# A change to a kernel

A Trainium2 kernel in Tile. Each change is traced through the code before it is run; then its result is given, and at the end why.

## The inputs

From the reference program:

~~~python
kernel_name = 'mk_conv_preact_d4_conv_nchw256_f1c7cb'
~~~

The reference program's inputs, by name, type and shape:

~~~text
x: float32 [4, 256, 56, 56]
L0_conv_reduce_w: float32 [64, 256]
L0_conv_reduce_b: float32 [64]
L0_conv_span_w: float32 [784, 64]
L0_conv_span_b: float32 [784]
L1_conv_w1: float32 [256, 256, 3, 3]
L1_conv_g1: float32 [256]
L1_conv_b1: float32 [256]
L1_conv_rm1: float32 [256]
L1_conv_rv1: float32 [256]
L1_conv_w2: float32 [256, 256, 3, 3]
L1_conv_g2: float32 [256]
L1_conv_b2: float32 [256]
L1_conv_rm2: float32 [256]
L1_conv_rv2: float32 [256]
L2_conv_w1: float32 [64, 256]
L2_conv_bn1_gamma: float32 [64]
L2_conv_bn1_beta: float32 [64]
L2_conv_bn1_mean: float32 [64]
L2_conv_bn1_var: float32 [64]
L2_conv_w2: float32 [784, 64]
L2_conv_b2: float32 [784]
L2_conv_bn2_gamma: float32 [256]
L2_conv_bn2_beta: float32 [256]
L2_conv_bn2_mean: float32 [256]
L2_conv_bn2_var: float32 [256]
L3_conv_W: float32 [256, 256]
L3_conv_b: float32 [256]
~~~

## The kernel

This version passes the check below. Parts that the changes do not touch are left out, as marked.

~~~python
from contextlib import ExitStack
import numpy as np
import concourse.bass as bass
import concourse.tile as tile
from concourse import mybir
from concourse._compat import with_exitstack
from concourse.masks import make_identity
F32 = mybir.dt.float32
AF = mybir.ActivationFunctionType
ALU = mybir.AluOpType
PSUM = bass.MemoryType.PSUM
DRAM = bass.MemoryType.DRAM
P = 128
B, C, H, W = 4, 256, 56, 56
NB = C // P
HW = H * W
PAD = 3
HP, WP = H + 2 * PAD, W + 2 * PAD
R = 64
G, GC = 16, 16
GB = P // GC
KK = 7
CR = 8
NCHUNK = H // CR
GN_EPS = 1e-5
BN_EPS = 1e-5
TY, TX = 3, 8
QY, QX = TY + KK - 1, TX + KK - 1
Q = QY * QX
NTY, NTX = -(-H // TY), W // TX
# ... lines 31 to 41 left out
WT, WPOS = W // 4, 6
CV_ROWS = 20
C1_ROWS = [(0, 20), (20, 38), (38, 56)]
C2_ROWS = [(0, 16), (16, 36), (36, 56)]
ST_ROWS = 4
(L1_G1, L1_B1, L1_M1, L1_V1, L1_G2, L1_B2, L1_M2, L1_V2, L2_G, L2_B, L2_M, L2_V, L3_B) = range(13)
(L0_RB, L2_G1, L2_B1, L2_M1, L2_V1) = range(5)
def run(g):
    for _ in g:
        pass
# ... lines 52 to 71 left out
):
    nc = tc.nc
    const = ctx.enter_context(tc.tile_pool(name="const", bufs=1))
    small = ctx.enter_context(tc.tile_pool(name="small", bufs=3))
# ... lines 76 to 113 left out
    bn = {}
    def batch_norms():
# ... lines 116 to 124 left out
        s1, t1 = bn_fold("bn1", by_channel, L1_G1, L1_B1, L1_M1, L1_V1, NB)
        s2, t2 = bn_fold("bn2", by_channel, L1_G2, L1_B2, L1_M2, L1_V2, NB)
# ... lines 127 to 133 left out
        bn.update(par=par_of, s1=s1, t1=t1, s2=s2, t2=t2, s3=s3, t3=t3, s4=s4_of, t4=t4)
    norm_sb = const.tile([P, 4, B, 2, NB], F32, name="norm_sb")
    norms = [[[norm_sb[:, i, b, k, :] for k in range(2)] for b in range(B)] for i in range(4)]
    def new_sums(n, pool, bufs=2):
        return pool.tile([P, n, 6], F32, name="st", bufs=bufs)
    def norm_steps(st, one_bank, layer, b, cb):
        rstd, shift = (t[:, cb : cb + 1] for t in norms[layer][b])
        mv = small.tile([P, 2], F32, name="mv")
        nc.vector.bn_aggr(mv, st)
        yield
        ps = one_bank()
        nc.tensor.matmul(ps[:, 0:1], gavg_sb, mv[:, 0:1], start=True, stop=True)
        yield
        gm = small.tile([P, 1], F32, name="gm")
        nc.vector.tensor_copy(gm, ps[:, 0:1])
        d = small.tile([P, 1], F32, name="d")
        nc.vector.tensor_sub(d, mv[:, 0:1], gm)
        nc.vector.tensor_mul(d, d, d)
        nc.vector.tensor_add(d, d, mv[:, 1:2])
        yield
        ps = one_bank()
        nc.tensor.matmul(ps[:, 0:1], gavg_sb, d, start=True, stop=True)
        yield
        rsqrt_eps(rstd, ps[:, 0:1], GN_EPS)
        yield
        nc.vector.scalar_tensor_tensor(shift, gm, -1.0, rstd, ALU.mult, ALU.mult)
        yield
    def mark():
        return len(nc.cur_bb.bb.instructions)
    def in_order(since):
        last = {}
        for i in nc.cur_bb.bb.instructions[since:]:
            if i.engine in last:
                tc.add_manual_dep(
                    i,
                    last[i.engine].name,
                    mybir.DependencyInfo(mybir.DependencyClass.NoSync, mybir.DependencyReason.DATA),
                    reason="program order",
                )
            last[i.engine] = i
    def field(t):
        return t[:, ZF : ZF + KK * QX].rearrange("p (y x) -> p y x", x=QX)[:, :, :KK]
    def involution_layer(layer, xin, xout, red, span, sb):
        with ExitStack() as es:
            wpool = es.enter_context(tc.tile_pool(name="iw", bufs=1))
            big = es.enter_context(tc.tile_pool(name="ibig", bufs=1))
            work = es.enter_context(tc.tile_pool(name="iwork", bufs=2))
            banks = es.enter_context(tc.tile_pool(name="banks", bufs=4, space=PSUM))
            def two_banks():
                return banks.tile([P, 2, 512], F32, name="ps")
            def one_bank():
                return two_banks()[:, 0, :]
            xs_of = {}
            def load(b, cb, parts=1):
                t = big.tile([P, HW], F32, name="xs", bufs=3)
                xs_of[b, cb] = t
                n = NCHUNK // parts
                for j in range(0, NCHUNK, n):
                    at = slice(j * CR * W, min(j + n, NCHUNK) * CR * W)
                    nc.sync.dma_start(t[:, at], xin[b][cb][:, at])
# ... lines 194 to 200 left out
            def make_tables(z_sb, zb_sb, span, sb, scratch, eng):
# ... lines 202 to 229 left out
                pair = two_banks()
# ... lines 231 to 246 left out
            def sums(b, cb):
# ... lines 248 to 252 left out
            sums_of = {}
            units = [(b, cb) for b in range(B) for cb in range(NB)]
            columns = [(b, cb, tx) for b, cb in units for tx in range(NTX)]
# ... lines 256 to 258 left out
            def next_strip():
# ... lines 260 to 262 left out
                rstd, shift = (t[:, cb : cb + 1] for t in norms[layer][b])
                st = strip_sb
                strips.append(st)
                lo, hi = max(0, tx * TX - PAD), min(W, tx * TX + TX + PAD)
                at = lo - (tx * TX - PAD)
# ... lines 268 to 280 left out
            def next_windows():
# ... lines 282 to 286 left out
                ps = two_banks().rearrange("p i n -> p (i n)")
# ... lines 288 to 291 left out
                for j in range(1, TY):
                    cut = TY * QX * j
                    at = window(j)
                    nc.sync.dma_start(xw[: Q - cut, at : at + n, :], xw[cut:Q, 0:n, :])
                    eng = nc.sync if layer == 2 or j == 1 else nc.gpsimd
                    eng.dma_start(xw[Q - cut : Q, at : at + n, :], xw[:cut, 1 : 1 + n, :])
            h_of = {}
            def bottleneck(b):
                rstd, shift = norms[layer][b]
# ... lines 301 to 307 left out
                ps = one_bank()
# ... lines 309 to 322 left out
                for j in range(NH):
                    rows = min(ROWS_H, H - j * ROWS_H)
                    ps = one_bank()
# ... lines 326 to 342 left out
            def tap_matrices(b, cb, hooks):
                hp = h_of[b]
                kt = big.tile([Q, GB, TP // PB, NT, PB], F32, name="kt")
                for n in range(GB // 2 * TP // PB):
                    gp, pb = divmod(n, TP // PB)
                    ps = two_banks()
# ... lines 349 to 360 left out
                    if n % 4 == 1:
                        for i in range(2):
                            for k in range(PB):
                                nc.scalar.activation(
# ... lines 365 to 367 left out
                                    bias=zb_sb[:, cb * GB + g0 + i, p0 + k : p0 + k + 1],
# ... lines 369 to 381 left out
            def apply(b, cb, kt, tx, xw):
                img = xs_of[b, cb].rearrange("p (h w) -> p h w", w=W)
                y0 = 0
                for ng, tys, nty, rows in O_PARTS:
                    pair = two_banks()
# ... lines 387 to 403 left out
                    part = un.rearrange("p (i n) -> p i n", i=nb)
# ... lines 405 to 433 left out
            def gx_tile():
                return work.tile([P, CR * W], F32, name="gx", bufs=3)
# ... lines 436 to 439 left out
                    xs_of[None] = big.tile([P, HW], F32, name="xs", bufs=3)
                return xs_of[None][:, at : at + n]
            def channel_mean(b, cb):
                xs = xs_of[b, cb]
                rstd, shift = norms[3][b]
                if cb == 0:
                    first_of[b] = small.tile([P, NB], F32, name="first")
# ... lines 447 to 460 left out
                ps = one_bank()
                pair = two_banks()
                for j in range(4):
                    at = slice(32 * j, 32 * j + 32)
                    nc.tensor.matmul(ps[at, 0:1], by[1], one, start=True, stop=True)
                for j in range(NCHUNK):
                    at = slice(32 * (j % 4), 32 * (j % 4) + 32)
                    nc.tensor.matmul(
                        pair[at, j // 4, : CR * W], by[0], xs[:, j * CR * W : (j + 1) * CR * W], start=True, stop=True
                    )
                add = small.tile([P, 1], F32, name="add")
                nc.vector.tensor_copy(add, ps[:, 0:1])
                for k in range(2):
                    n = min(4, NCHUNK - 4 * k)
                    ms = dead(b, cb, (2 * cb + k) * CR * W, CR * W)
                    nc.scalar.activation(
                        ms[: 32 * n], pair[: 32 * n, k, : CR * W], AF.Identity, bias=add[: 32 * n]
                    )
                    nc.sync.dma_start(m_dram[b][cb][4 * k : 4 * k + n], ms[0 : 32 * n : 32])
                nc.sync.dma_start(m2_of[cb], m_dram[b][cb].rearrange("j (r w) -> (j r) w", w=W))
                yield
            def gate_factors(b):
                w3_sb = [dead(b, 1, 4 * CR * W + ci * C, C) for ci in range(NB)]
                for ci in range(NB):
                    nc.sync.dma_start(w3_sb[ci], w3[ci * P : (ci + 1) * P])
                cf = small.tile([P, NB], F32, name="cf")
                cf_of[b] = cf
                yield
                for co in range(NB):
                    ps = one_bank()
                    for ci in range(NB):
                        nc.tensor.matmul(
                            ps[:, 0:1],
                            w3_sb[ci][:, co * P : (co + 1) * P],
                            first_of[b][:, ci : ci + 1],
                            start=(ci == 0),
                            stop=(ci == NB - 1),
                        )
                    nc.scalar.activation(
                        cf[:, co : co + 1], ps[:, 0:1], AF.Sigmoid, bias=cp[:, co, L3_B : L3_B + 1]
                    )
                yield
                ps = one_bank()
                for i in range(2):
                    at = slice(i * R, i * R + W)
                    for cb in range(NB):
                        nc.tensor.matmul(
                            ps[at, :H],
                            m2_of[cb],
                            cs_sb[:, i * H : (i + 1) * H],
# ... lines 511 to 513 left out
                yield
                for i in range(2):
                    at = slice(i * R, i * R + W)
                    nc.vector.tensor_copy(half[at], ps[at, :H])
                yield
                ps = one_bank()
                nc.tensor.matmul(ps[:H, :W], half, cs2_sb, start=True, stop=True)
                scale = small.tile([P, NB], F32, name="gscale")
                bias = small.tile([P, NB], F32, name="gbias")
                nc.vector.tensor_mul(scale, cf, norms[3][b][0])
                nc.vector.tensor_scalar_add(scale, scale, 1.0)
                nc.vector.tensor_mul(bias, cf, norms[3][b][1])
                gate_of[b] = scale, bias
                yield
                sf = small.tile([H, W], F32, name="sf", bufs=1)
                nc.vector.tensor_copy(sf, ps[:H, :W])
                nc.sync.dma_start(sf_dram[b].rearrange("j (r w) -> (j r) w", w=W), sf)
                yield
            sf_of, gate_of = {}, {}
            def gate_chunk(b, j, cb):
                rstd, shift = norms[3][b]
                at = slice(j * CR * W, (j + 1) * CR * W)
                if cb == 0:
                    sf_of[b] = work.tile([P, CR * W], F32, name="sfb", bufs=2)
                    nc.gpsimd.dma_start(sf_of[b], sf_dram[b][j : j + 1].to_broadcast([P, CR * W]))
                sf = sf_of[b]
                xs = gx_tile()
                nc.gpsimd.dma_start(xs, xout[b][cb][:, at])
                yield
                xn = work.tile([P, CR * W], F32, name="gn", bufs=1)
                nc.gpsimd.tensor_scalar(
                    xn, xs, rstd[:, cb : cb + 1], shift[:, cb : cb + 1], ALU.mult, ALU.add
                )
                scale, bias = (t[:, cb : cb + 1] for t in gate_of[b])
                nc.gpsimd.tensor_scalar(xs, xs, scale, bias, ALU.mult, ALU.add)
                nc.gpsimd.tensor_tensor(xn, xn, sf, ALU.mult)
                nc.gpsimd.tensor_tensor(xs, xs, xn, ALU.add)
                nc.gpsimd.dma_start(ov[b, cb][:, at], xs)
                yield
            def last_gates(b):
                rstd, shift = norms[3][b]
                for j in range(NCHUNK):
                    at = slice(j * CR * W, (j + 1) * CR * W)
                    sf = one_bank()[:, : CR * W]
# ... lines 558 to 566 left out
                    for cb in range(NB):
                        xs = xs_of[b, cb][:, at]
                        xn = gx_tile()
                        nc.scalar.activation(
                            xn, xs, AF.Identity, bias=shift[:, cb : cb + 1], scale=rstd[:, cb : cb + 1]
                        )
                        nc.vector.scalar_tensor_tensor(xn, sf, cf_of[b][:, cb : cb + 1], xn, ALU.add, ALU.mult)
                        eng = nc.vector if cb == 1 else nc.gpsimd
                        eng.tensor_tensor(xs, xs, xn, ALU.add)
                        (nc.sync if cb == 1 else nc.gpsimd).dma_start(ov[b, cb][:, at], xs)
            def step(g):
                return lambda: next(g, None)
            def place(hooks, g, at):
                for n in at:
                    hooks.setdefault(n, []).append(step(g))
            def norm_of(layer, b, cb, st):
                return norm_steps(st, one_bank, layer, b, cb)
            hooks0 = {}
            if layer == 0:
                for cb in range(NB):
                    run(sums(0, cb))
                    run(norm_of(0, 0, cb, sums_of[0, cb]))
                scratch = big.tile([P, HW], F32, name="xs", bufs=3)
                run(bottleneck(0))
                run(make_tables(z_sb, zb_sb, span, sb, scratch, nc.scalar))
                batch_norms()
                n0 = NB * KK * KK * GB + KK * KK + ZN
                z2 = scratch[:, n0 : n0 + G // 2 * ZN].rearrange("p (g z) -> p g z", g=G // 2)
                n0 += G // 2 * ZN
                zb2 = scratch[:Q, n0 : n0 + G * TP].rearrange("p (g t) -> p g t", g=G)
                tables2 = make_tables(z2, zb2, span2, sb2, scratch, nc.sync)
# ... lines 598 to 600 left out
                since = mark()
                place(hooks0, tables2, (3, 14, 21))
                hooks0.setdefault(22, []).append(save)
            else:
                since = mark()
                nc.scalar.dma_start(z_sb, z2_dram)
                nc.scalar.dma_start(zb_sb, zb2_dram)
                run(bottleneck(0))
            next_strip()
            for i in range(NXW):
                hooks0.setdefault(2 + 5 * i, []).extend((next_windows, next_strip))
            def last_column(sums):
                return lambda: sums(NTX - 1)
            def load_step(b, cb):
                return lambda: load(b, cb)
            chunks, begun = [], [0, 0]
            def advance(i):
                def go():
                    if begun[i] < len(chunks):
                        next(chunks[begun[i]], None)
# ... lines 621 to 624 left out
            for u, (b, cb) in enumerate(units):
                hooks = hooks0 if u == 0 else {}
                if prev is not None:
                    pb, pc, st, last_sums = prev
                    hooks.setdefault(1, []).append(last_column(last_sums))
                    place(hooks, norm_of(layer + 1, pb, pc, st), (2, 6, 7, 11, 12, 13))
                    if layer == 2:
                        place(hooks, channel_mean(pb, pc), (13, 17))
                        if pc == 1:
                            place(hooks, gate_factors(pb), (17, 24, 27, 28, 30, 31))
                    if layer == 2 and cb == 1 and b > 0:
                        for n in (16, 22, 28):
                            hooks.setdefault(n, []).extend((next_gate, next_load))
                if b + 1 < B:
                    n = (23 if u == 0 else 16) if layer == 0 else (26, 21)[cb]
                    hooks.setdefault(n, []).append(load_step(b + 1, cb))
                if layer == 0 and cb == 1 and b + 1 < B:
                    place(hooks, norm_of(0, b + 1, 0, sums_of[b + 1, 0]), (15, 19, 20, 24, 25, 26))
                kt = tap_matrices(b, cb, hooks)
                early = [[] for _ in range(NTX)]
                late = [[] for _ in range(NTX)]
                if b + 1 < B:
                    if layer == 0:
                        g = sums(b + 1, cb)
                        if cb == 0:
                            for tx in range(NTX):
                                late[tx].append(step(g))
                        else:
                            late[0] += [step(g)] * 4
                            late[1] += [step(g)] * 4
                            def norm_last():
                                yield from norm_of(0, b + 1, 1, sums_of[b + 1, 1])
                            g = norm_last()
                            late[1].append(step(g))
                            late[2] += [step(g)] * 2
                            late[3] += [step(g)] * 3
                            g = bottleneck(b + 1)
                            late[3].append(step(g))
                            late[4] += [step(g)] * 4
                            late[5] += [step(g)] * 3
                            early[6] += [step(g)] * 2
                    elif cb == 1:
                        g = bottleneck(b + 1)
                        late[0].append(step(g))
                        late[1] += [step(g)] * 2
                        for tx in range(2, 6):
                            late[tx].append(step(g))
                        early[6] += [step(g)] * 2
# ... lines 673 to 675 left out
                        late[1] += [next_load, next_load]
                    for tx in range(2, NTX) if cb == 0 else range(NTX - 1):
                        late[tx] += [next_gate, next_load]
                st = new_sums(NTX, work, 3)
                img = xs_of[b, cb].rearrange("p (h w) -> p h w", w=W)
                def column_sums(tx, st=st, img=img):
                    nc.vector.bn_stats(st[:, tx, :], img[:, :, tx * TX : (tx + 1) * TX])
                for tx in range(NTX):
                    for f in early[tx]:
                        f()
                    apply(b, cb, kt, tx, xws[u * NTX + tx])
                    next_windows()
                    next_strip()
                    if tx > 0:
                        column_sums(tx - 1)
                    for f in late[tx]:
                        f()
                if layer == 0 or b + 1 < B:
                    (nc.gpsimd if layer == 0 else nc.sync).dma_start(xout[b][cb], xs_of[b, cb])
                prev = b, cb, st, column_sums
            b, cb, st, last_sums = prev
            last_sums(NTX - 1)
            run(norm_of(layer + 1, b, cb, st))
            if layer == 2:
                factors = gate_factors(b)
                run(channel_mean(b, cb))
                for _ in range(4):
                    next(factors)
                last_gates(b)
            in_order(since)
    def conv_layer(xin, xout):
# ... lines 707 to 742 stand in the diff
            ph2 = wpool.tile([P, 4, NB, H + 2, WT + 1], F32, name="ph2")
            nc.gpsimd.memset(ph2[:, 0, :, :, 0:1], 0.0)
            nc.gpsimd.memset(ph2[:, 1, :, :, WT : WT + 1], 0.0)
# ... lines 746 to 902 stand in the diff
def _layout(inputs):
    f = {k: np.asarray(v) for k, v in inputs.items()}
    def span(w):
        w = w.reshape(NB, GB, KK * KK, R).transpose(0, 3, 2, 1)
        return w.reshape(NB * R, KK * KK, GB)
    def span_bias(b):
        return np.repeat(b.reshape(G, KK * KK), GC, axis=0)
    def conv(w):
        return w.transpose(1, 2, 3, 0).reshape(C, 9, C)
    cpar = [f[f"L1_conv_{n}"] for n in ("g1", "b1", "rm1", "rv1", "g2", "b2", "rm2", "rv2")]
    cpar += [f[f"L2_conv_bn2_{n}"] for n in ("gamma", "beta", "mean", "var")]
    cpar += [f["L3_conv_b"]]
    rpar = [f["L0_conv_reduce_b"]]
    rpar += [f[f"L2_conv_bn1_{n}"] for n in ("gamma", "beta", "mean", "var")]
    n = np.arange(H)
    angle = 2.0 * np.pi * ((n[:, None] * n[None, :]) % H) / H
    cos, sin = np.cos(angle), np.sin(angle)
    cs2 = np.zeros((P, W))
    cs2[:W] = cos
    cs2[R : R + W] = -sin
    arrays = {
        "x": f["x"],
        "red0": f["L0_conv_reduce_w"].T,
        "red2": f["L2_conv_w1"].T,
        "span0": span(f["L0_conv_span_w"]),
        "span2": span(f["L2_conv_w2"]),
        "sb0": span_bias(f["L0_conv_span_b"]),
        "sb2": span_bias(f["L2_conv_b2"]),
        "wc1": conv(f["L1_conv_w1"]),
        "wc2": conv(f["L1_conv_w2"]),
# ... lines 933 to 939 left out
    return {k: np.ascontiguousarray(v) for k, v in arrays.items()}
def kernel(**inputs):
    import concourse.bacc as _bacc
    from concourse.bass_utils import run_bass_kernel_spmd as _run
    nc = _bacc.Bacc("TRN2", target_bir_lowering=False, num_devices=1)
    arrays, args = {}, []
    for name, a in _layout(inputs).items():
        arrays[f"in_{name}_dram"] = a
        args.append(
            nc.dram_tensor(f"in_{name}_dram", a.shape, mybir.dt.from_np(a.dtype), kind="ExternalInput").ap()
        )
    args.append(nc.dram_tensor("out_0_dram", (B, C, H, W), F32, kind="ExternalOutput").ap())
# ... lines 952 to 955 left out
~~~

## The check

Each version is built for the chip and then run in the instruction-level simulator with its race detector on. The run must end, and the outputs must be finite and agree with the reference within bounds. A version can fail by a data race, a semaphore race, a deadlock, NaN or inf, wrong values, a read of memory that it has not written, or a refusal by the build. The simulator fills memory that was never written with NaN and refuses most reads of bytes that still belong to an earlier tile. Tile gives a tile its slot at its first write; tiles of one tag take their slots in the order in which the code first writes them, while other ready work may be reordered; a deadlock over slots is found when the kernel is built.

## Change 1, to the kernel above

~~~diff
--- before.py
+++ after.py
@@ -707,36 +707,44 @@
         with ExitStack() as es:
             wpool = es.enter_context(tc.tile_pool(name="cw", bufs=1))
             work = es.enter_context(tc.tile_pool(name="cwork", bufs=2))
-            mm_ps = es.enter_context(tc.tile_pool(name="cmm_ps", bufs=6, space=PSUM))
-            gn_ps = es.enter_context(tc.tile_pool(name="cgn_ps", bufs=2, space=PSUM))
+            mm_ps = es.enter_context(tc.tile_pool(name="cmm_ps", bufs=8, space=PSUM))
             def one_bank():
-                return gn_ps.tile([P, 512], F32, name="gn")
-            xb_of = {}
-            def load(b):
-                xb_of[b] = work.tile([P, NB, HW], F32, name="xb", bufs=1)
-                y0 = 0
-                for _, y1 in C1_ROWS:
-                    y1 = min(H, y1 + 1)
-                    for cb in range(NB):
-                        nc.sync.dma_start(xb_of[b][:, cb, y0 * W : y1 * W], xin[b][cb][:, y0 * W : y1 * W])
-                    y0 = y1
-            u_sb = [wpool.tile([P, NB, 3, WPOS, C], F32, name=f"u{i}_sb") for i in range(2)]
-            def weights(i):
-                u, wc = u_sb[i], (wc1, wc2)[i]
+                return mm_ps.tile([P, 512], F32, name="mm")
+            tt, stt = nc.vector.tensor_tensor, nc.vector.scalar_tensor_tensor
+            ptt = nc.gpsimd.tensor_tensor
+            u1_sb = wpool.tile([P, NB, 4, WPOS, C], F32, name="u1_sb")
+            u2_sb = wpool.tile([P, NB, 3, WPOS, C], F32, name="u2_sb")
+            def new_xr():
+                return work.tile([P, CV_ROWS * W], F32, name="xr")
+            def row_weights(u, wc):
+                ws = []
                 for ci in range(NB):
                     w = wc[ci * P : (ci + 1) * P].rearrange("c (y x) n -> c y x n", y=3)
-                    w1 = work.tile([P, 3, C], F32, name="w1")
-                    nc.scalar.dma_start(u[:, ci, :, 0, :], w[:, :, 0, :])
-                    nc.scalar.dma_start(u[:, ci, :, 5, :], w[:, :, 2, :])
+                    w1 = new_xr()[:, : 3 * C].rearrange("p (y n) -> p y n", y=3)
+                    nc.scalar.dma_start(u[:, ci, :3, 0, :], w[:, :, 0, :])
+                    nc.scalar.dma_start(u[:, ci, :3, 5, :], w[:, :, 2, :])
                     nc.scalar.dma_start(w1, w[:, :, 1, :])
-                    w0, w2 = u[:, ci, :, 0, :], u[:, ci, :, 5, :]
-                    u1, u2, u3, u4 = (u[:, ci, :, k, :] for k in range(1, 5))
-                    nc.vector.tensor_tensor(u2, w0, w2, ALU.add)
-                    nc.vector.tensor_tensor(u1, u2, w1, ALU.add)
-                    nc.vector.tensor_tensor(u2, u2, w1, ALU.subtract)
-                    nc.vector.scalar_tensor_tensor(u4, w2, 4.0, w0, ALU.mult, ALU.add)
-                    nc.vector.scalar_tensor_tensor(u3, w1, 2.0, u4, ALU.mult, ALU.add)
-                    nc.vector.scalar_tensor_tensor(u4, w1, -2.0, u4, ALU.mult, ALU.add)
+                    ws.append((w1, *(u[:, ci, :3, k, :] for k in range(WPOS))))
+                yield
+                for w1, w0, u1, u2, u3, u4, w2 in ws:
+                    tt(u2, w0, w2, ALU.add)
+                    tt(u1, u2, w1, ALU.add)
+                    tt(u2, u2, w1, ALU.subtract)
+                    yield
+                for w1, w0, u1, u2, u3, u4, w2 in ws:
+                    stt(u4, w2, 4.0, w0, ALU.mult, ALU.add)
+                    stt(u3, w1, 2.0, u4, ALU.mult, ALU.add)
+                    stt(u4, w1, -2.0, u4, ALU.mult, ALU.add)
+                    yield
+            def y_tile(k):
+                return work.tile([P, NB * CV_ROWS * WT], F32, name=f"y{k}", bufs=1)
+            def column_weights(ci, ks, eng, scratch):
+                at = slice(ks[0], ks[1] + 1, ks[1] - ks[0])
+                w0, w1, w2, w3_ = (u1_sb[:, ci, y, at, :] for y in range(4))
+                s = y_tile(scratch)[:, : 2 * C].rearrange("p (k n) -> p k n", k=2)
+                eng.tensor_tensor(s, w0, w2, ALU.add)
+                eng.tensor_tensor(w3_, s, w1, ALU.subtract)
+                eng.tensor_tensor(w1, s, w1, ALU.add)
             ph1 = wpool.tile([P, 4, CV_ROWS + 2, WT + 1], F32, name="ph1")
             nc.gpsimd.memset(ph1[:, 0, :, 0:1], 0.0)
             nc.gpsimd.memset(ph1[:, 1, :, WT : WT + 1], 0.0)
@@ -746,157 +754,362 @@
             for j in range(4):
                 for y in (0, H + 1):
                     nc.gpsimd.memset(ph2[:, j, :, y, :], 0.0)
-            norm_of = {}
-            def norm(b):
+            scale_of = {}
+            def scales(b):
                 rstd, shift = norms[1][b]
-                shift2 = small.tile([P, NB], F32, name="shift2")
-                nc.vector.tensor_add(shift2, shift, bn["t2"])
-                norm_of[b] = rstd, shift, shift2
+                t = small.tile([P, 3, NB], F32, name="cscale")
+                nc.vector.tensor_add(t[:, 0, :], shift, bn["t2"])
+                nc.vector.reciprocal(t[:, 1, :], rstd)
+                nc.vector.tensor_mul(t[:, 1, :], t[:, 1, :], bn["s2"])
+                nc.vector.tensor_scalar_mul(t[:, 2, :], t[:, 1, :], 1.0 / 6)
+                scale_of[b] = t
+            s1_6 = wpool.tile([P, NB], F32, name="s1_6")
+            nc.vector.tensor_scalar_mul(s1_6, bn["s1"], 1.0 / 6)
+            n_chunks = 3 * B
+            xb_of, v_of, v2_of, xr_of = {}, {}, {}, {}
+            def rows1(i):
+                y0, y1 = C1_ROWS[i % 3]
+                return y0, y1, max(0, y0 - 1), min(H, y1 + 1)
+            def load(i, ci):
+                _, _, lo, hi = rows1(i)
+                xb = work.tile([P, (CV_ROWS + 2) * W], F32, name="xb", bufs=1)
+                xb_of[i, ci] = xb
+                nc.sync.dma_start(xb[:, : (hi - lo) * W], xin[i // 3][ci][:, lo * W : hi * W])
+            def load_residual(i, co):
+                y0, y1 = C2_ROWS[i % 3]
+                xr = new_xr()
+                xr_of[i, co] = xr
+                nc.sync.dma_start(xr[:, : (y1 - y0) * W], xin[i // 3][co][:, y0 * W : y1 * W])
+            def phases(i, ci):
+                y0, y1, lo, hi = rows1(i)
+                n, r0 = y1 - y0 + 2, lo - (y0 - 1)
+                rstd, shift = norms[1][i // 3]
+                if y0 == 0:
+                    nc.vector.memset(ph1[:, :, 0, :], 0.0)
+                if y1 == H:
+                    nc.vector.memset(ph1[:, :, n - 1, :], 0.0)
+                xr = xb_of[i, ci][:, : (hi - lo) * W].rearrange("p (r t j) -> p j r t", t=WT, j=4)
+                for j in range(4):
+                    q, t0 = (j + 1) % 4, (j + 1) // 4
+                    nc.scalar.activation(
+                        ph1[:, q, r0 : r0 + hi - lo, t0 : t0 + WT],
+                        xr[:, j],
+                        AF.Identity,
+                        bias=shift[:, ci : ci + 1],
+                        scale=rstd[:, ci : ci + 1],
+                    )
+                    yield
             def transform(v, ci, ph, n):
                 d = [ph[:, j, :, :WT] for j in range(4)] + [ph[:, j, :, 1:] for j in range(2)]
                 vs = [v[:, k, ci, : n * WT].rearrange("p (r t) -> p r t", t=WT) for k in range(WPOS)]
+                ptt(vs[0], d[0], d[2], ALU.subtract)
+                ptt(vs[5], d[5], d[3], ALU.subtract)
+                yield
                 tmp = [work.tile([P, CV_ROWS + 2, WT], F32, name=f"d{k}", bufs=1) for k in range(3)]
                 a, c, e = (t[:, :n] for t in tmp)
-                tt, stt = nc.vector.tensor_tensor, nc.vector.scalar_tensor_tensor
                 stt(a, d[2], -4.0, d[4], ALU.mult, ALU.add)
+                yield
                 stt(c, d[1], -4.0, d[3], ALU.mult, ALU.add)
+                yield
                 tt(vs[1], a, c, ALU.add)
+                yield
                 tt(vs[2], a, c, ALU.subtract)
+                yield
                 tt(c, d[4], d[2], ALU.subtract)
+                yield
                 tt(e, d[3], d[1], ALU.subtract)
+                yield
                 stt(vs[3], e, 2.0, c, ALU.mult, ALU.add)
+                yield
                 stt(vs[4], e, -2.0, c, ALU.mult, ALU.add)
-                tt(a, d[0], d[2], ALU.subtract)
-                stt(vs[0], c, 0.25, a, ALU.mult, ALU.add)
-                tt(a, d[5], d[3], ALU.subtract)
-                stt(vs[5], e, -4.0, a, ALU.mult, ALU.add)
-            def new_v():
-                return work.tile([P, WPOS, NB, (CV_ROWS + 2) * WT], F32, name="v")
-            def input1(b, i):
-                y0, y1 = C1_ROWS[i]
+                yield
+                stt(vs[0], c, 0.25, vs[0], ALU.mult, ALU.add)
+                yield
+                stt(vs[5], e, -4.0, vs[5], ALU.mult, ALU.add)
+                yield
+            def new_v(key):
+                v_of[key] = work.tile([P, WPOS, NB, (CV_ROWS + 2) * WT], F32, name="v")
+                return v_of[key]
+            def input1(i, ci):
+                y0, y1, _, _ = rows1(i)
                 n = y1 - y0 + 2
-                lo, hi = max(0, y0 - 1), min(H, y1 + 1)
-                rstd, shift, _ = norm_of[b]
-                v = new_v()
+                v = new_v((1, i)) if ci == 0 else v_of[1, i]
+                yield from transform(v, ci, ph1[:, :, :n, :], n)
+            def input2(i, ci):
+                y0, y1 = C2_ROWS[i % 3]
+                v = new_v((2, i)) if ci == 0 else v_of[2, i]
+                yield from transform(v, ci, ph2[:, :, ci, y0 : y1 + 2, :], y1 - y0 + 2)
+            def columns(i, k):
+                y0, y1, _, _ = rows1(i)
+                m = (y1 - y0) // 2
+                v = v_of[1, i][:, k]
+                top, bottom = (
+                    v[:, :, r * WT : (r + 2 * m) * WT].rearrange("p c (r e t) -> p c e r t", e=2, t=WT) for r in (0, 2)
+                )
+                d = [top[:, :, 0], top[:, :, 1], bottom[:, :, 0], bottom[:, :, 1]]
+                for pair in (((1, 2, ALU.add), (2, 1, ALU.subtract)), ((0, 2, ALU.subtract), (1, 3, ALU.subtract))):
+                    t = work.tile([P, 2 * NB, CV_ROWS // 2 * WT], F32, name="v2", bufs=5)
+                    v2_of.setdefault((i, k), []).append(t)
+                    for e, (p, q, op) in enumerate(pair):
+                        o = t[:, e * NB : (e + 1) * NB, : m * WT].rearrange("p c (r t) -> p c r t", t=WT)
+                        ptt(o, d[p], d[q], op)
+            KS = (1, 2, 3, 4, 0, 5)
+            def run_all(items, n):
+                for _ in range(min(n, len(items))):
+                    items.pop(0)()
+            def conv1(i, after, tail):
+                y0, y1, _, _ = rows1(i)
+                n = y1 - y0
+                m = n // 2 * WT
+                mi = {k: y_tile(t) for k, t in ((1, 0), (2, 1), (3, 2), (4, 3), (0, 4), (5, 5))}
+                mi = {k: t[:, : NB * n * WT] for k, t in mi.items()}
+                a, b = (y_tile(t)[:, : NB * n * WT] for t in (6, 7))
+                for s, k in enumerate(KS):
+                    (va, vb) = v2_of[i, k]
+                    banks = []
+                    for v2, e, y in ((va, 0, 1), (va, 1, 3), (vb, 0, 0), (vb, 1, 2)):
+                        ps = one_bank()
+                        banks.append(ps[:, : NB * m])
+                        for co in range(NB):
+                            for ci in range(NB):
+                                nc.tensor.matmul(
+                                    ps[:, co * m : (co + 1) * m],
+                                    u1_sb[:, ci, y, k, co * P : (co + 1) * P],
+                                    v2[:, e * NB + ci, :m],
+                                    start=(ci == 0),
+                                    stop=(ci == NB - 1),
+                                )
+                    m1, m2, m0, m3 = banks
+                    h = work.tile([P, NB * CV_ROWS // 2 * WT], F32, name="h")[:, : NB * m]
+                    nc.scalar.copy(h, m1)
+                    o = mi[k].rearrange("p (r e t) -> p e r t", e=2, t=WT)
+                    by_row_ = lambda t: t.rearrange("p (r t) -> p r t", t=WT)
+                    tt(o[:, 0], by_row_(h), by_row_(m2), ALU.add)
+                    tt(h, h, m2, ALU.subtract)
+                    run_all(after[2 * s], 99)
+                    stt(o[:, 0], o[:, 0], 0.5, by_row_(m0), ALU.mult, ALU.add)
+                    stt(o[:, 1], by_row_(h), 0.5, by_row_(m3), ALU.mult, ALU.subtract)
+                    if s + 2 < WPOS:
+                        columns(i, KS[s + 2])
+                    if s == 1:
+                        ptt(a, mi[1], mi[2], ALU.add)
+                    if s == 2:
+                        tt(mi[1], mi[2], mi[1], ALU.subtract)
+                    if s == 3:
+                        ptt(b, mi[3], mi[4], ALU.add)
+                    if s == 4:
+                        tt(mi[3], mi[3], mi[4], ALU.subtract)
+                        stt(mi[0], a, -1.0 / 6, mi[0], ALU.mult, ALU.add)
+                        stt(mi[0], b, 1.0 / 24, mi[0], ALU.mult, ALU.add)
+                        ptt(b, b, a, ALU.subtract)
+                    run_all(after[2 * s + 1], 99)
+                def outputs(*js):
+                    for j in js:
+                        y = (mi[0], mi[3], b, mi[5])[j].rearrange("p (c r t) -> p c r t", c=NB, t=WT)
+                        s1 = s1_6 if j in (1, 2) else bn["s1"]
+                        q, t0 = (j + 1) % 4, (j + 1) // 4
+                        for co in range(NB):
+                            nc.scalar.activation(
+                                ph2[:, q, co, y0 + 1 : y1 + 1, t0 : t0 + WT],
+                                y[:, co],
+                                AF.Relu,
+                                bias=bn["t1"][:, co : co + 1],
+                                scale=s1[:, co : co + 1],
+                            )
+                def first():
+                    stt(mi[5], mi[1], 1.0 / 6, mi[5], ALU.mult, ALU.add)
+                    outputs(0)
+                def second():
+                    stt(mi[5], mi[3], 1.0 / 3, mi[5], ALU.mult, ALU.add)
+                    stt(mi[3], mi[3], 0.5, mi[1], ALU.mult, ALU.add)
+                    outputs(2, 3)
+                tail += [first, second, lambda: outputs(1)]
+            def conv2(i, after, sums, tail):
+                y0, y1 = C2_ROWS[i % 3]
+                n = y1 - y0
+                m = n * WT
+                bb = i // 3
+                rstd, sc = norms[1][bb][0], scale_of[bb]
+                v = v_of[2, i]
+                tiles = {}
+                def part(k, co):
+                    if k not in tiles:
+                        tiles[k] = y_tile({"q": 1, "p": 0, "t": 3, "r": 2, "ya": 4, "yd": 5}[k])
+                    return tiles[k][:, co * m : (co + 1) * m]
+                for co in range(NB):
+                    x = xr_of[i, co][:, : n * W]
+                    xj = x.rearrange("p (r t j) -> p j r t", t=WT, j=4)
+                    def residual(y, j, x=xj, co=co):
+                        s = sc[:, 2 if j in (1, 2) else 1, co : co + 1]
+                        y = y.rearrange("p (r t) -> p r t", t=WT)
+                        stt(y, y, s, x[:, j], ALU.mult, ALU.add)
+                    def rectified(y, j, co=co):
+                        nc.scalar.activation(
+                            rj[:, j],
+                            y.rearrange("p (r t) -> p r t", t=WT),
+                            AF.Relu,
+                            bias=sc[:, 0, co : co + 1],
+                            scale=rstd[:, co : co + 1],
+                        )
+                    for s, k in enumerate(KS):
+                        ps = one_bank()[:, :m]
+                        j = 0
+                        for ci in range(NB):
+                            for dy in range(3):
+                                nc.tensor.matmul(
+                                    ps,
+                                    u2_sb[:, ci, dy, k, co * P : (co + 1) * P],
+                                    v[:, k, ci, dy * WT : dy * WT + m],
+                                    start=(j == 0),
+                                    stop=(j == NB * 3 - 1),
+                                )
+                                j += 1
+                        if s == 0:
+                            q = part("q", co)
+                            nc.scalar.copy(q, ps)
+                        elif s == 1:
+                            p = part("p", co)
+                            tt(p, q, ps, ALU.add)
+                            tt(q, ps, q, ALU.subtract)
+                        elif s == 2:
+                            t = part("t", co)
+                            nc.scalar.copy(t, ps)
+                        elif s == 3:
+                            r = part("r", co)
+                            tt(r, t, ps, ALU.add)
+                            tt(t, t, ps, ALU.subtract)
+                        elif s == 4:
+                            res = work.tile([P, CV_ROWS * W], F32, name="res", bufs=1)[:, : n * W]
+                            rj = res.rearrange("p (r t j) -> p j r t", t=WT, j=4)
+                            ya = part("ya", co)
+                            stt(ya, p, -1.0 / 6, ps, ALU.mult, ALU.add)
+                            stt(ya, r, 1.0 / 24, ya, ALU.mult, ALU.add)
+                            residual(ya, 0)
+                            rectified(ya, 0)
+                            tt(r, r, p, ALU.subtract)
+                            residual(r, 2)
+                            rectified(r, 2)
+                        else:
+                            yd = part("yd", co)
+                            stt(yd, q, 1.0 / 6, ps, ALU.mult, ALU.add)
+                            stt(yd, t, 1.0 / 3, yd, ALU.mult, ALU.add)
+                            residual(yd, 3)
+                            rectified(yd, 3)
+                            stt(t, t, 0.5, q, ALU.mult, ALU.add)
+                            residual(t, 1)
+                            rectified(t, 1)
+                        run_all(after[WPOS * co + s], 99)
+                    def finish(x=x, res=res, co=co):
+                        ptt(x, x, res, ALU.add)
+                        nc.gpsimd.dma_start(xout[bb][co][:, y0 * W : y1 * W], x)
+                    def stats(ks, x=x, co=co):
+                        for k in ks:
+                            at = (k * ST_ROWS - y0) * W
+                            nc.vector.bn_stats(sums[co][:, k, :], x[:, at : at + ST_ROWS * W])
+                    ks = list(range(y0 // ST_ROWS, y1 // ST_ROWS))
+                    rest = [finish, lambda f=stats, ks=ks: f(ks[:2]), lambda f=stats, ks=ks: f(ks[2:])]
+                    if co == 0:
+                        for at, f in zip((6, 9, 10), rest):
+                            after[at].append(f)
+                    else:
+                        tail += rest
+            def step(g):
+                return lambda: next(g, None)
+            def place(after, g, at):
+                for k in at:
+                    after[k].append(step(g))
+            order = [(1, 0)]
+            for i in range(1, n_chunks):
+                order += [(1, i), (2, i - 1)]
+            order.append((2, n_chunks - 1))
+            sums_of = {}
+            load(0, 0)
+            weights1, weights2 = row_weights(u1_sb, wc1), row_weights(u2_sb, wc2)
+            next(weights1)
+            run(phases(0, 0))
+            load(0, 1)
+            run(input1(0, 0))
+            next(weights1)
+            column_weights(0, (1, 2), nc.gpsimd, 0)
+            run(phases(0, 1))
+            load(1, 0)
+            run(input1(0, 1))
+            next(weights1)
+            column_weights(1, (1, 2), nc.gpsimd, 1)
+            scales(0)
+            for k in KS[:2]:
+                columns(0, k)
+            run(weights1)
+            for k, (ks, eng) in enumerate((((3, 4), nc.vector), ((0, 5), nc.gpsimd))):
                 for ci in range(NB):
-                    if y0 == 0:
-                        nc.gpsimd.memset(ph1[:, :, 0, :], 0.0)
-                    if y1 == H:
-                        nc.gpsimd.memset(ph1[:, :, n - 1, :], 0.0)
-                    xr = xb_of[b][:, ci, lo * W : hi * W].rearrange("p (r t j) -> p j r t", t=WT, j=4)
-                    r0 = lo - (y0 - 1)
-                    for j in range(4):
-                        q, t0 = (j + 1) % 4, (j + 1) // 4
-                        nc.scalar.activation(
-                            ph1[:, q, r0 : r0 + hi - lo, t0 : t0 + WT],
-                            xr[:, j],
-                            AF.Identity,
-                            bias=shift[:, ci : ci + 1],
-                            scale=rstd[:, ci : ci + 1],
-                        )
-                    transform(v, ci, ph1[:, :, :n, :], n)
-                return v
-            def input2(i):
-                y0, y1 = C2_ROWS[i]
-                v = new_v()
-                for ci in range(NB):
-                    transform(v, ci, ph2[:, :, ci, y0 : y1 + 2, :], y1 - y0 + 2)
-                return v
-            def products(v, u, co, n):
-                ms = {}
-                for k in (1, 2, 3, 4, 0, 5):
-                    ps = mm_ps.tile([P, 512], F32, name="mm")
-                    i = 0
-                    for ci in range(NB):
-                        for dy in range(3):
-                            nc.tensor.matmul(
-                                ps[:, : n * WT],
-                                u[:, ci, dy, k, co * P : (co + 1) * P],
-                                v[:, k, ci, dy * WT : (dy + n) * WT],
-                                start=(i == 0),
-                                stop=(i == NB * 3 - 1),
-                            )
-                            i += 1
-                    ms[k] = ps[:, : n * WT]
-                tmp = [work.tile([P, CV_ROWS * WT], F32, name=f"y{k}") for k in range(6)]
-                p, q, r, t, y0, y3 = (x[:, : n * WT] for x in tmp)
-                tt, stt = nc.vector.tensor_tensor, nc.vector.scalar_tensor_tensor
-                nc.scalar.mul(q, ms[1], -1.0 / 6)
-                stt(p, ms[2], -1.0 / 6, q, ALU.mult, ALU.add)
-                stt(q, ms[2], 1.0 / 6, q, ALU.mult, ALU.add)
-                nc.scalar.mul(t, ms[3], 1.0 / 24)
-                stt(r, ms[4], 1.0 / 24, t, ALU.mult, ALU.add)
-                stt(t, ms[4], -1.0 / 24, t, ALU.mult, ALU.add)
-                tt(y0, ms[0], p, ALU.add)
-                tt(y0, y0, r, ALU.add)
-                stt(y3, t, 8.0, q, ALU.mult, ALU.add)
-                tt(y3, y3, ms[5], ALU.add)
-                stt(q, t, 2.0, q, ALU.mult, ALU.add)
-                stt(p, r, 4.0, p, ALU.mult, ALU.add)
-                return [y.rearrange("p (r t) -> p r t", t=WT) for y in (y0, q, p, y3)]
-            def conv1(v, i):
-                y0, y1 = C1_ROWS[i]
-                for co in range(NB):
-                    ys = products(v, u_sb[0], co, y1 - y0)
-                    for j in range(4):
-                        q, t0 = (j + 1) % 4, (j + 1) // 4
-                        nc.scalar.activation(
-                            ph2[:, q, co, y0 + 1 : y1 + 1, t0 : t0 + WT],
-                            ys[j],
-                            AF.Relu,
-                            bias=bn["t1"][:, co : co + 1],
-                            scale=bn["s1"][:, co : co + 1],
-                        )
-            def conv2(b, v, i, sums):
-                y0, y1 = C2_ROWS[i]
-                n = (y1 - y0) * W
-                rstd, _, shift2 = norm_of[b]
-                for co in range(NB):
-                    xr = work.tile([P, CV_ROWS * W], F32, name="xr", bufs=3)
-                    xs = xr[:, :n]
-                    nc.sync.dma_start(xs, xin[b][co][:, y0 * W : y1 * W])
-                    res = work.tile([P, CV_ROWS * W], F32, name="res", bufs=1)
-                    nc.scalar.activation(
-                        res[:, :n], xs, AF.Identity, bias=shift2[:, co : co + 1], scale=rstd[:, co : co + 1]
-                    )
-                    ys = products(v, u_sb[1], co, y1 - y0)
-                    rj = res[:, :n].rearrange("p (r t j) -> p j r t", t=WT, j=4)
-                    for j in range(4):
-                        nc.vector.scalar_tensor_tensor(
-                            rj[:, j], ys[j], bn["s2"][:, co : co + 1], rj[:, j], ALU.mult, ALU.add
-                        )
-                    nc.vector.scalar_tensor_tensor(xs, res[:, :n], 0.0, xs, ALU.max, ALU.add)
-                    for k in range(y0 // ST_ROWS, y1 // ST_ROWS):
-                        at = (k * ST_ROWS - y0) * W
-                        nc.vector.bn_stats(sums[co][:, k, :], xs[:, at : at + ST_ROWS * W])
-                    nc.gpsimd.dma_start(xout[b][co][:, y0 * W : y1 * W], xs)
-            load(0)
-            norm(0)
-            v = input1(0, 0)
-            weights(0)
-            for b in range(B):
-                for i in range(3):
-                    nv = input1(b, i + 1) if i < 2 else None
-                    if i == 2:
-                        nv = input2(0)
-                    if i == 2 and b + 1 < B:
-                        load(b + 1)
-                    conv1(v, i)
-                    v = nv
-                    if b == 0 and i == 0:
-                        weights(1)
-                sums = [new_sums(H // ST_ROWS, work) for _ in range(NB)]
-                for i in range(3):
-                    if i < 2:
-                        nv = input2(i + 1)
-                        if i == 1 and b + 1 < B:
-                            norm(b + 1)
-                    elif b + 1 < B:
-                        nv = input1(b + 1, 0)
-                    conv2(b, v, i, sums)
-                    v = nv
-                for co in range(NB):
-                    run(norm_steps(sums[co], one_bank, 2, b, co))
+                    column_weights(ci, ks, eng, 2 + 2 * k + ci)
+            run(phases(1, 0))
+            load(1, 1)
+            next(weights2)
+            since = mark()
+            tail1, tail2 = [], []
+            for s, (conv, i) in enumerate(order):
+                after = [[] for _ in range(12)]
+                nxt = order[s + 1] if s + 1 < len(order) else None
+                if conv == 1:
+                    if tail2:
+                        after[0].append(tail2.pop(0))
+                    if nxt is not None and nxt[0] == 2:
+                        j = nxt[1]
+                        place(after, input2(j, 0), (0, 0, 0, 1, 1, 2, 2, 3, 3, 4, 4))
+                        place(after, input2(j, 1), (4, 5, 5, 5, 6, 6, 7, 7, 8, 8, 9))
+                        if j == 0:
+                            place(after, weights2, (5, 7, 9, 11, 11))
+                        if i + 1 < n_chunks:
+                            g = phases(i + 1, 0)
+                            place(after, g, (6, 7, 8, 9, 9))
+                            after[9].append(lambda i=i: load(i + 1, 1))
+                    else:
+                        j = nxt[1]
+                        place(after, input1(j, 0), (0, 0, 0, 1, 1, 2, 2, 3, 3, 4, 4))
+                        g = phases(j, 1)
+                        place(after, g, (5, 5, 5, 5, 5))
+                        after[5].append(lambda j=j: load(j + 1, 0))
+                        place(after, input1(j, 1), (6, 6, 7, 7, 8, 8, 8, 9, 9, 9, 9))
+                        for k in range(2):
+                            after[10].append(lambda j=j, k=k: columns(j, KS[k]))
+                    conv1(i, after, tail1)
+                else:
+                    if i % 3 == 0:
+                        sums_of[i // 3] = [new_sums(H // ST_ROWS, work, 4) for _ in range(NB)]
+                    for k, f in zip((0, 0, 1), tail1):
+                        after[k].append(f)
+                    tail1 = []
+                    for f in tail2:
+                        after[1].append(f)
+                    tail2 = []
+                    load_residual(i, 0)
+                    if nxt is not None and nxt[0] == 1:
+                        j = nxt[1]
+                        place(after, input1(j, 0), (1, 2, 2, 2, 3, 3, 3, 3, 3, 4, 4))
+                        place(after, phases(j, 1), (4, 4, 5, 5, 5))
+                        if j + 1 < n_chunks:
+                            after[5].append(lambda j=j: load(j + 1, 0))
+                        place(after, input1(j, 1), (6, 6, 6, 7, 7, 7, 8, 8, 8, 9, 9))
+                        for k in range(2):
+                            after[9 + k].append(lambda j=j, k=k: columns(j, KS[k]))
+                    elif nxt is not None:
+                        j = nxt[1]
+                        place(after, input2(j, 0), (3, 4, 4, 4, 5, 5, 5, 5, 5, 6, 6))
+                        place(after, input2(j, 1), (6, 7, 7, 7, 8, 8, 8, 9, 9, 10, 10))
+                    after[2].append(lambda i=i: load_residual(i, 1))
+                    if i % 3 == 2 and i + 1 < n_chunks:
+                        after[8].append(lambda i=i: scales(i // 3 + 1))
+                    if i % 3 == 0 and i > 0:
+                        for co in range(NB):
+                            g = norm_steps(sums_of[i // 3 - 1][co], one_bank, 2, i // 3 - 1, co)
+                            place(after, g, [4 + co, 5 + co, 6 + co, 7 + co, 8 + co, 9 + co])
+                    conv2(i, after, sums_of[i // 3], tail2)
+            for f in tail2:
+                f()
+            for co in range(NB):
+                run(norm_steps(sums_of[B - 1][co], one_bank, 2, B - 1, co))
+            pass
     involution_layer(0, src[0], src[1], red0, span0, sb0)
     conv_layer(src[1], src[2])
     involution_layer(2, src[2], src[3], red2, span2, sb2)
~~~

### Trace

1. The diff, in order.
   - Pools: `cmm_ps` goes from 6 to 8 banks with one tag `mm`, and `cgn_ps` goes.
   - Weights: `u1_sb` gains a fourth row index. `u2_sb` keeps three. Middle taps use tag `xr` (bufs 2). `column_weights` uses `y{k}` scratch (bufs 1).
   - `scales`, `s1_6`, `load`, `load_residual` and `phases` are new or reworked, with `xb` bufs 1.
   - `transform` becomes a generator and two of its subtractions move to gpsimd. `input1` and `input2` become generators.
   - `columns` adds tag `v2` (bufs 5).
   - `conv1` becomes 2-D: four banks per k, tiles `y0`..`y7`, and three closures appended to `tail`.
   - `conv2` keeps three row taps, shares `y` tags, and defers finish and stats.
   - A software pipeline over `order` replaces the plain loops, with no ordering call after `since = mark()` (`pass`).

2. PSUM space. 8 slots of 2 KiB fill the 8 banks. The widest use is `ps[:, :NB*m]` with m = 10*14 = 140, so 280 fp32, under 512. The co=0 group ends before the co=1 group starts in the same bank. The Trainium skill's PSUM page says a starting matmul clears the written bits and not the data, so the closed group keeps its sums.

3. SBUF growth in bytes per partition.
   - Old: u 73728, ph 33120, xb 25088, w1 6144, v 29568, d 3696, y 13440, xr 13440, res 4480, st 672. Sum 203376.
   - New: u 86016, ph 33120, xr 8960, y 8*2240 = 17920, xb 4928, v 29568, d 3696, v2 11200, h 2240, res 4480, st 1344. Sum 203472, plus `s1_6` at 8 and about 48 more in `small`.
   - Growth is some 150 bytes before padding. The const pool is left out, so the total cannot be formed.

4. Is the column transform right? `columns` makes d1+d2, d2-d1, d0-d2 and d1-d3. The weights are `w1 = s + w1`, `w3_ = s - w1`, with rows 0 and 2 unchanged. Outputs are 0.5(m1+m2)+m0 and 0.5(m1-m2)-m3, which is the 2-output, 3-tap form. `bottom` ends at row 2+2m = 22, exactly the tile's 22 rows. For n=18, m=9 and the row slices still fit.

5. Is the row-direction inverse right? Output 2 is (b-a)/6 through `s1_6`. The old form was 4r+p = (m3+m4)/6-(m1+m2)/6, the same. Output 3 adds (m3-m4)/3 and (m2-m1)/6, matching 8t+q+m5. Output 1 is (0.5(m3-m4)+(m2-m1))/6, matching 2t+q. The arithmetic holds.

6. Operands. gpsimd handles only SBUF tiles (among them `v`, `v2`, `mi`, `a`, `b`, `ph`, `x`, `res`). PSUM operands go to vector or scalar, one tensor each. `scalar.copy(h, m1)` first moves m1 to SBUF, so `tt(..h.., ..m2..)` has one PSUM input.

7. Generators. `transform` yields 11 times, and each placement list has 11 entries. `phases` yields four times against five. `weights2` needs four more halves and gets five calls. `input1(1,0)` ends by after[4] and `phases(1,1)` writes `ph1` at after[5], so `ph1` is consistent there.

8. Who writes the interior of `ph2`? Only `outputs(...)`, inside `first`, `second` and the lambda in `tail += [first, second, lambda: outputs(1)]`. The memsets cover border columns and rows 0 and 57 only. So the question is when each tail runs.

9. `order = [(1, 0)]`, then `order += [(1, i), (2, i - 1)]`, giving (1,0), (1,1), (2,0), (1,2), (2,1), and so on. Tails are drained only in the conv 2 branch: `for k, f in zip((0, 0, 1), tail1)`. The conv 1 branch handles `tail2` alone.

10. First trip, (1,0): nxt is (1,1), so input1(1) is placed and `conv1(0)` leaves three closures in `tail1`. None is called.

11. Second trip, (1,1): nxt is (2,0), so `place(after, input2(j, 0), (0, 0, 0, 1, ...))` with j=0 runs during `conv1(1)`. It reads `ph2[:, :, 0, 0:18, :]`, rows 0 to 17. Its first line is `ptt(vs[0], d[0], d[2], ALU.subtract)`. Rows 1 to 17 inside have been written by nothing at that point in the code. The later outputs are ordered after these reads as a write-after-read, so no schedule supplies the data first. This is a read of unwritten bytes, or of bytes left by the previous layer's tiles.

12. Third trip, (2,0): `tail1` now holds six closures. `zip` takes three, those of conv1(0), and `tail1 = []` drops those of conv1(1). Rows 21 to 38 of `ph2` are not written for image 0, and `input2(1)` in trip (1,2) reads rows 16 to 37. A second instance of the same fault.

13. Does the early tail miss also lock slots? `conv1(1)` writes a new `y0` tile at s=0 while `first` of conv1(0), later in the code, still reads the old `mi[1]` in `y0` (bufs 1). In strict program order this would be a cycle. Here the ordering call is absent. `first` needs only old `mi` tiles, and `outputs` needs only the `ph2` reads of input2(0). Those need the `v` slot of (1,0), free after conv1(0)'s `columns`. None of these needs the new `y0`, so a reordering scheduler has a way out. The deadlock is possible, not certain.

14. Steady state, for example (1,2) then (2,1). conv2 writes `y1` at s=0 (old mi2, last read at s=2 of conv1), `y0` at s=1 after both closures in after[0], and `y2` at s=3 after `outputs(1)` in after[1]. That part is coherent, so only the opening pair of conv1 stages breaks it.

15. Weighing. The read of `ph2` interior before any write follows from dependencies on every schedule. A slot cycle at build would come earlier, but it depends on the scheduler refusing to move `first` ahead. NaN or wrong values would only follow the refused read. The forecast is failure on a read of bytes never written in `ph2`, with a build-time deadlock as the main rival.

Verdict before the run: it reads memory that it has not written, or goes out of bounds (chance of passing: 3 in 100).

### Result

The version read memory that it had not written, or went out of bounds.

~~~text
RuntimeError: Attempt to read data for sbuf tensor ph2_7942 (id: 292) accessed memory that's potentially conflicting with
  - kt_7051 (line 345, id: 263)
~~~

## Trying a fix

Steps 11 and 12 found it: `input2(0, 0)` reads `ph2` (`ph2_7942`, id 292) before the closures in `tail1` write its interior. Bytes that it reads still belong to `kt_7051` (line 345, id 263), the involution layer's tap tile. The conv 1 branch must drain `tail1` before `conv1` starts.

~~~diff
--- before.py
+++ after.py
@@ -1053,4 +1053,7 @@
                 nxt = order[s + 1] if s + 1 < len(order) else None
                 if conv == 1:
+                    for f in tail1:
+                        f()
+                    tail1 = []
                     if tail2:
                         after[0].append(tail2.pop(0))
~~~

The three closures of `conv1(0)` now precede both `input2(0, 0)` and the new `y0`, so rows 1 to 20 are written and no `y` slot is held across its successor's first write. `tail1` then holds only three closures at (2,0), so `zip` drops none. Later conv 1 trips find it empty. No tile is added. The remaining risk is a second fault in the long schedule, since the failed run ended before most of it; recounted tags `v`, `xb`, `xr` and `v2` fit. Chance of passing: 86 in 100.

The patched version passed the check.

The run confirms that draining `tail1` ahead of `conv1` cures the fault, and it showed no second one; the patched version was not run on a chip. It gives up the deferral of one opening tail, in code order only. A drain after `conv1` in trip (1,0) would serve as well. The run passed with `pass` in place of an ordering call, so the check needed none here.

## Why change 1 failed

The rule that decides the case comes from the check: the simulator refuses most reads of bytes that still belong to an earlier tile, this one among them. The old kernel was protected because its `conv1` wrote `ph2` at once and `input2(0)` stood after `conv1` of chunks 0 and 1.

By the code, a chip would be harmed too: stale bytes would enter conv 2, and the dropped outputs would never be written.

The trace in hindsight. Steps 8 to 11 decided it, and they hold. Recounted and holding: 203376 and 203472 bytes, 11 yields, rows 0 to 17, rows 21 to 38, and six closures of which `zip` takes three.

The result settles, of step 11's choice between never-written bytes and old ones, that `kt` held at least some of the bytes read. It also settles step 13's open doubt, since no slot deadlock stopped the build. Step 3 could form no total without the left-out pools; space did not stop the build. The loss in step 12 is absent from the patched version, because `tail1` is empty before `conv1(1)` fills it.

To carry over. When a change defers a stage's writes into closures that a later stage drains, list the stage order from its first trips and check that every closure runs before the reads that need the bytes it writes. Where two producer stages run back to back, also check that no closure is dropped.
